# A change to a kernel

A Trainium2 kernel in raw Bass. Each change is traced through the code before it is run; then its result is given, and at the end why.

## The inputs

The reference program's inputs, by name, type and shape:

~~~text
r_dense_x: float32 [2048, 128]
ids: int32 [2048, 26]
tbl_0: float32 [12500, 128]
tbl_1: float32 [1250, 128]
tbl_2: float32 [12500, 128]
tbl_3: float32 [125000, 128]
tbl_4: float32 [12500, 128]
tbl_5: float32 [12500, 128]
tbl_6: float32 [1000, 128]
tbl_7: float32 [12500, 128]
tbl_8: float32 [1000, 128]
tbl_9: float32 [1250, 128]
tbl_10: float32 [12500, 128]
tbl_11: float32 [1000, 128]
tbl_12: float32 [1000, 128]
tbl_13: float32 [1000, 128]
tbl_14: float32 [1000, 128]
tbl_15: float32 [1250, 128]
tbl_16: float32 [1250, 128]
tbl_17: float32 [1250, 128]
tbl_18: float32 [1250, 128]
tbl_19: float32 [1250, 128]
tbl_20: float32 [1250, 128]
tbl_21: float32 [1000, 128]
tbl_22: float32 [1000, 128]
tbl_23: float32 [1250, 128]
tbl_24: float32 [1000, 128]
tbl_25: float32 [1000, 128]
W_top1: float32 [479, 512]
b_top1: float32 [512]
W_top2: float32 [512, 256]
b_top2: float32 [256]
W_top3: float32 [256, 1]
~~~

## The kernel

This version passes the check below. Lines that stand in the diff are not repeated here, as marked.

~~~python
from contextlib import ExitStack
import numpy as np
import concourse.bass as bass
from concourse import mybir
from concourse.alu_op_type import AluOpType as ALU
ACT = mybir.ActivationFunctionType
F32 = mybir.dt.float32
F32R = mybir.dt.float32r
I32 = mybir.dt.int32
P = 128
B = 2048
# ... lines 12 to 20 stand in the diff
GATHERED = [f for f in range(F) if f not in ONE_HOT]
NO, NG = len(ONE_HOT), len(GATHERED)
# ... lines 23 to 28 stand in the diff
GROUP = 4
# ... lines 30 to 55 stand in the diff
        def sb(name, shape, dt=F32):
            return ctx.enter_context(nc.sbuf_tensor(name, shape, dt))
        def pb(name, shape):
            return ctx.enter_context(nc.psum_tensor(name, shape, F32))
        def sem(name):
# ... lines 61 to 70 stand in the diff
        warm = sb("warm", [P, 1])
        ident = sb("ident", [P, P])
        lower = sb("lower", [P, PK, PK])
        zs = sb("zs", [P, GS, Q])
        packed = [sb(f"packed{t}", [P, PK, NF]) for t in range(CT)]
        zt = sb("zt", [P, NZ + 1, CS])
        h1 = sb("h1", [P, T1, CS])
        h2 = sb("h2", [P, T2, CS])
        w1 = sb("w1", [P, NZ + 1, H1])
        w2 = sb("w2", [P, T1, H2])
        cols = sb("cols", [P, T1 + T2 + T2])
        y = sb("y", [P, TILES])
        stage = [b[:, a:a + n, :].rearrange("p a s -> p (a s)").rearrange("p (k d) -> p k d", k=KT)
# ... lines 84 to 97 stand in the diff
        s_raw = [sem(f"s_raw{j}") for j in range(NO)]
        s_w = sem("s_w")
        s_cols = sem("s_cols")
        s_out = sem("s_out")
        s_ident = sem("s_ident")
        s_const = sem("s_const")
        s_own = sem("s_own")
        s_high = sem("s_high")
        s_low = sem("s_low")
        s_unit = sem("s_unit")
        s_unit_used = sem("s_unit_used")
        s_tr = sem("s_tr")
        s_lk = sem("s_lk")
        s_turned = sem("s_turned")
        s_xdense = sem("s_xdense")
        s_gpart = sem("s_gpart")
        s_zero = sem("s_zero")
        s_zs = sem("s_zs")
        s_pack1 = sem("s_pack1")
        s_packed = sem("s_packed")
        s_ztps = sem("s_ztps")
# ... lines 119 to 193 stand in the diff
        @block.gpsimd
        def _(pool):
            def gather(n, g):
                for r in GROUPS[g]:
                    pool.indirect_dma_start(
                        rows[n % ROW_BUFS][:, r, :], None, t_[f"tbl_{GATHERED[r]}"],
                        bass.IndirectOffsetOnAxis(ap=gather_ids[:, n, r:r + 1], axis=0)
                    ).then_inc(s_rows[n % ROW_BUFS][g], 16)
            pool.iota(own_i[:, :], pattern=[[1, KT]], base=0, channel_multiplier=KT).then_inc(s_const, 1)
            pool.memset(ident[:, :], 0.0).then_inc(s_ident, 1)
            pool.memset(lower[:, :, :], 1.0).then_inc(s_const, 1)
            pool.wait_ge(s_ident, 1)
            pool.affine_select(out=ident[:, :], in_=ident[:, :], compare_op=ALU.not_equal, fill=1.0,
                               base=0, pattern=[[-1, P]], channel_multiplier=1).then_inc(s_ident, 1)
            pool.wait_ge(s_const, 2)
# ... lines 209 to 303 stand in the diff
                               ps_zt[0:ZT[-1][1], FULL * P:(FULL + 1) * P]).then_inc(s_zt, 1)
            def relu1(m, j):
                act.wait_ge(s_mlp, m * MLP_USES + j + 1)
                nc.scalar.activation(h1[:, j, :], mlp_bank(j)[:, 0:CS], ACT.Relu, bias=cols[:, j:j + 1]
                                     ).then_inc(s_act, 1)
            def relu2(m, j):
                act.wait_ge(s_mlp, m * MLP_USES + T1 + j + 1)
                nc.scalar.activation(h2[:, j, :], mlp_bank(T1 + j)[:, 0:CS], ACT.Relu,
                                     bias=cols[:, T1 + j:T1 + j + 1]).then_inc(s_act, 1)
            def keep_y(m):
                act.wait_ge(s_mlp, m * MLP_USES + MLP_USES)
                nc.scalar.copy(y[:, m * CT:(m + 1) * CT], mlp_bank(T1 + T2)[:, 0:CT]).then_inc(s_act, 1)
            def last_relu1(t, j):
                act.wait_ge(s_mlp, last(t) + j + 1)
                nc.scalar.activation(h1[:, j, t * P:(t + 1) * P], last1_bank(t, j), ACT.Relu, bias=cols[:, j:j + 1]
                                     ).then_inc(s_act, 1)
            def last_relu2(t, j):
                act.wait_ge(s_mlp, last(t) + T1 + j + 1)
                nc.scalar.activation(h2[:, j, t * P:(t + 1) * P], last2_bank(t, j), ACT.Relu,
# ... lines 323 to 401 stand in the diff
                for k in range(KT):
                    pe.wait_ge(s_unit, k + 1)
# ... lines 404 to 465 stand in the diff
                    pe.wait_ge(s_zt, m * CT + CT)
                    pe.wait_ge(s_densez, m * 16 + 16)
                if j >= 2:
                    pe.wait_ge(s_act, m * MLP_USES + j - 1)
                elif j == 0 and m > 0:
                    pe.wait_ge(s_act, m * MLP_USES)
                for k in range(NZ + 1):
                    r = ZT[k][1] if k < NZ else D
                    i = nc.tensor.matmul(mlp_bank(j)[:, 0:CS], w1[0:r, k, j * P:(j + 1) * P], zt[0:r, k, :],
                                         start=(k == 0), stop=(k == NZ))
                i.then_inc(s_mlp, 1)
            def layer2(m, j):
                pe.wait_ge(s_act, m * MLP_USES + T1)
                for k in range(T1):
                    i = nc.tensor.matmul(mlp_bank(T1 + j)[:, 0:CS], w2[:, k, j * P:(j + 1) * P], h1[:, k, :],
                                         start=(k == 0), stop=(k == T1 - 1))
                i.then_inc(s_mlp, 1)
            def layer3(m):
                pe.wait_ge(s_act, m * MLP_USES + T1 + T2)
                for t in range(CT):
                    for k in range(T2):
                        i = nc.tensor.matmul(mlp_bank(T1 + T2)[:, t:t + 1], h2[:, k, t * P:(t + 1) * P],
                                             cols[:, T1 + T2 + k:T1 + T2 + k + 1], start=(k == 0), stop=(k == T2 - 1))
# ... lines 489 to 496 stand in the diff
                    pe.wait_ge(s_act, last(t) + 1)
                for k in range(NZ + 1):
                    r = ZT[k][1] if k < NZ else D
                    i = nc.tensor.matmul(last1_bank(t, j), w1[0:r, k, j * P:(j + 1) * P], zt[0:r, k, t * P:(t + 1) * P],
                                         start=(k == 0), stop=(k == NZ))
                i.then_inc(s_mlp, 1)
            def last2(t, j):
                pe.wait_ge(s_act, last(t) + T1)
                for k in range(T1):
                    i = nc.tensor.matmul(last2_bank(t, j), w2[:, k, j * P:(j + 1) * P], h1[:, k, t * P:(t + 1) * P],
                                         start=(k == 0), stop=(k == T1 - 1))
                i.then_inc(s_mlp, 1)
            def last3():
                for t in range(CT):
                    pe.wait_ge(s_act, last(t + 1))
                    for k in range(T2):
                        i = nc.tensor.matmul(last3_bank()[:, t:t + 1], h2[:, k, t * P:(t + 1) * P],
                                             cols[:, T1 + T2 + k:T1 + T2 + k + 1], start=(k == 0), stop=(k == T2 - 1))
# ... lines 515 to 595 stand in the diff
                last2(1, j)
            last3()
def pair_row(a, b):
    f, g = min(a, b), max(a, b)
    return f * NF - f * (f + 1) // 2 + (g - f - 1)
def kernel(**inputs):
    import concourse.bacc as bacc
    from concourse.bass_utils import run_bass_kernel_spmd
    nc = bacc.Bacc("TRN2", target_bir_lowering=False, num_devices=1)
    x = {name: np.ascontiguousarray(a) for name, a in inputs.items()}
    slots = [(i, k) if i < k else (NF - 1 - i, NF - k) for k in range(1, PK + 1) for i in range(NF)]
    perm = [pair_row(ORDER[f], ORDER[g]) for f, g in slots] + list(range(PAIRS, PAIRS + D))
    arrays = {name: x[name] for name in ["W_top2"] + [f"tbl_{f}" for f in GATHERED]}
    for f in ONE_HOT:
        arrays[f"tbl_{f}"] = np.concatenate([x[f"tbl_{f}"], np.zeros((KT * P - ROWS, D), np.float32)])
    arrays["w1"] = x["W_top1"][perm]
    arrays["cols"] = np.ascontiguousarray(np.concatenate(
        [x["b_top1"].reshape(T1, P), x["b_top2"].reshape(T2, P), x["W_top3"].reshape(T2, P)]).T)
# ... lines 614 to 621 stand in the diff
    build(nc, t_, out)
    r = run_bass_kernel_spmd(nc, [{f"in_{n}": a for n, a in arrays.items()}], core_ids=[0])
    return r.results[0]["out_y"]
~~~

## The check

Each version is built for the chip and then run in the instruction-level simulator with its race detector on. The run must end, and the outputs must be finite and agree with the reference within bounds. A version can fail by a data race, a semaphore race, a deadlock, NaN or inf, wrong values, a read of memory that it has not written, or a refusal by the build. The simulator fills memory that was never written with NaN and refuses most reads of bytes that still belong to an earlier tile.

## Change 1, to the kernel above

~~~diff
--- before.py
+++ after.py
@@ -12,9 +12,6 @@
 D = 128
 F = 26
 TILES = B // P
-CT = 2
-CHUNKS = TILES // CT
-CS = CT * P
 Q = 32
 QUADS = P // Q
 ONE_HOT = [6, 8, 11, 12, 13, 14, 21, 22, 24, 25]
@@ -23,6 +20,14 @@
 ROWS = 1000
 KT = 8
 assert ROWS <= KT * P
+WIDE = (2, 4, 4, 4, 2)
+CHUNKS = len(WIDE)
+FROM = [sum(WIDE[:k]) for k in range(CHUNKS + 1)]
+XT = max(WIDE)
+assert FROM[-1] == TILES
+N = XT * P
+STEPS = [(k, i) for k in range(CHUNKS) for i in range(NO * WIDE[k] // XT)]
+STEP0 = [STEPS.index((k, 0)) for k in range(CHUNKS)] + [len(STEPS)]
 DENSE = 26
 ORDER = GATHERED + [DENSE] + ONE_HOT
 NF = F + 1
@@ -30,26 +35,40 @@
 GROUPS = [list(range(g, min(g + GROUP, NG))) for g in range(0, NG, GROUP)]
 NGR = len(GROUPS)
 GS = NF - 1
-ROW_BUFS = 3
+ROW_BUFS = 2
 PK = (NF - 1) // 2
 PAIRS = PK * NF
 ZT = [(s, min(P, PAIRS - s)) for s in range(0, PAIRS, P)]
 NZ = len(ZT)
 FULL = sum(n == P for _, n in ZT)
+CT = 2
+CS = CT * P
+MLPS = TILES // CT
 H1, H2 = 512, 256
 T1, T2 = H1 // P, H2 // P
 MLP_USES = T1 + T2 + 1
-LP = NO // 2
+assert PAIRS == NF * (NF - 1) // 2 and NO % 2 == 0
+RING = KT
+USE = 2
 LB = 3
-RING = 8
-UNITS = LP * KT
-USE = 2
-assert PAIRS == NF * (NF - 1) // 2 and NO % 2 == 0 and RING == KT and KT % USE == 0
-CUT = (0, 4, NO)
+IDS = 4
 PARTS = 2
-LEAD = (0, 2, 8, 14, 20)
 SPLIT = list(range(2, NO)) + [0, 1]
-LAST = (CHUNKS - 1) * MLP_USES
+LAST = (MLPS - 1) * MLP_USES
+def released():
+    use, half = "use", "half"
+    r = [(use, 0), (use, 2), (use, 8), (use, 14), (use, 20), (half, 1), (use, 28)]
+    for k in range(1, CHUNKS):
+        a, e = FROM[k], STEP0[k]
+        per = KT // USE
+        if k > 1:
+            r.append((half, (a - 1) * PARTS + 1))
+        r.append((use, (e + 4) * per))
+        if k + 1 < CHUNKS:
+            r += [(use, (e + 6) * per), (use, (e + 8) * per), (use, (e + 10) * per), (half, (a + 1) * PARTS + 1),
+                  (half, (a + 2) * PARTS + 1), (half, (a + 2) * PARTS + 2)]
+    assert len(r) == TILES * 2
+    return r
 def build(nc, t_, out):
     ctx = ExitStack()
     with ctx:
@@ -61,10 +80,10 @@
             return ctx.enter_context(nc.semaphore(name))
         gather_ids = sb("gather_ids", [P, TILES, NG], I32)
         rows = [sb(f"rows{b}", [P, NG, D]) for b in range(ROW_BUFS)]
-        xt = sb("xt", [P, CS, NF])
+        xt = sb("xt", [P, N, NF])
         dense_x = sb("dense_x", [P, CS])
-        ids = [sb(f"ids{h}", [P, CUT[h + 1] - CUT[h], CS], I32) for h in range(2)]
-        onehot = sb("onehot", [P, RING, 2, CS], F32R)
+        ids = [sb(f"ids{b}", [P, N], I32) for b in range(IDS)]
+        onehot = sb("onehot", [P, RING, N], F32R)
         table = sb("table", [P, NO, 2, KT, D], F32R)
         own_i = sb("own_i", [P, KT], I32)
         own = sb("own", [P, KT])
@@ -84,14 +103,13 @@
                  for b, a, n in ((h1, 0, T1), (zt, 0, NZ + 1), (w1, 0, 2), (w1, 2, 2), (w2, 0, T1))]
         RAWS = len(stage) - 2
         raw = [stage[j] if j < 2 else stage[2 + (j - 2) % RAWS] for j in range(NO)]
-        ps_lk = [pb(f"ps_lk{i}", [P, 2, CS]) for i in range(LB)]
-        ps_tr = pb("ps_tr", [P, 512])
+        ps_lk = [pb(f"ps_lk{i}", [P, N]) for i in range(LB)]
+        ps_tr = pb("ps_tr", [P, GROUP * P])
         ps_gram = pb("ps_gram", [P, Q, Q])
         ps_mlp = pb("ps_mlp", [P, 512])
         ps_zt = pb("ps_zt", [P, 512])
         s_gids = sem("s_gids")
-        s_ids = [sem(f"s_ids{h}") for h in range(2)]
-        s_ids_a = sem("s_ids_a")
+        s_ids = [sem(f"s_ids{b}") for b in range(IDS)]
         s_densex = sem("s_densex")
         s_densez = sem("s_densez")
         s_rows = [[sem(f"s_rows{b}_{g}") for g in range(NGR)] for b in range(ROW_BUFS)]
@@ -119,75 +137,86 @@
         s_zt = sem("s_zt")
         s_mlp = sem("s_mlp")
         s_act = sem("s_act")
-        s_carrier = {e: sem(f"s_carrier_{e}") for e in ("dve", "pool", "sp")}
-        def bank(c, i):
-            return ps_lk[(c * LP + i) % LB]
+        s_carrier = {e: sem(f"s_carrier_{e}") for e in ("dve", "sp")}
+        def chunk_of(n):
+            return max(k for k in range(CHUNKS) if FROM[k] <= n)
+        def slot(n):
+            a = (n - FROM[chunk_of(n)]) * P
+            return slice(a, a + P)
         def mlp_bank(n):
             return (ps_mlp, ps_zt)[n % 2]
         def last(t):
             return LAST + t * (T1 + T2)
         def last1_bank(t, j):
-            return ps_lk[j][:, 0, 0:P] if j < LB else (ps_lk[0][:, 1, 0:P], ps_mlp[:, 0:P])[t]
+            return ps_lk[j][:, 0:P] if j < LB else (ps_lk[0][:, CS:CS + P], ps_mlp[:, 0:P])[t]
         def last2_bank(t, j):
-            return ((ps_mlp, ps_zt)[j][:, 0:P], ps_lk[j][:, 1, 0:P])[t]
+            return ((ps_mlp, ps_zt)[j][:, 0:P], ps_lk[j][:, CS:CS + P])[t]
         def last3_bank():
-            return ps_lk[2][:, 0, :]
+            return ps_lk[2][:, 0:CT]
         block = ctx.enter_context(nc.Block())
         @block.sync
         def _(sp):
-            def load_first_ids():
-                sp.dma_start(ids[0][:, 0:2, :].rearrange("p a s -> p (a s)"),
-                             t_["ids_onehot"][0:1, 0:2 * CS].to_broadcast([P, 2 * CS])).then_inc(s_ids_a, 16)
-                sp.dma_start(ids[0][:, 2:CUT[1], :].rearrange("p a s -> p (a s)"),
-                             t_["ids_onehot"][0:1, 2 * CS:CUT[1] * CS].to_broadcast([P, (CUT[1] - 2) * CS])
-                             ).then_inc(s_ids[0], 16)
-            def load_ids(c, h):
-                if c > 0:
-                    sp.wait_ge(s_unit, (c - 1) * UNITS + CUT[h + 1] // 2 * KT)
+            def load_ids(e):
+                if e >= IDS:
+                    sp.wait_ge(s_unit, (e - IDS + 1) * KT)
                     sp.sem_inc(s_carrier["sp"], 1)
-                sp.dma_start(ids[h][:, :, :].rearrange("p a s -> p (a s)"),
-                             t_["ids_onehot"][c:c + 1, CUT[h] * CS:CUT[h + 1] * CS].to_broadcast(
-                                 [P, (CUT[h + 1] - CUT[h]) * CS])
-                             ).then_inc(s_ids[h], 16)
-            def load_dense_x(c):
-                if c > 0:
-                    sp.wait_ge(s_xdense, c)
+                sp.dma_start(ids[e % IDS][:, :], t_["ids_onehot"][e:e + 1, :].to_broadcast([P, N])
+                             ).then_inc(s_ids[e % IDS], 16)
+            def load_dense_x(m):
+                if m > 0:
+                    sp.wait_ge(s_xdense, m)
                     sp.sem_inc(s_carrier["sp"], 1)
-                sp.dma_start(dense_x[:, :], t_["dense"][:, c * CS:(c + 1) * CS]).then_inc(s_densex, 16)
-            def load_dense_z(c):
-                if c > 0:
-                    sp.wait_ge(s_mlp, (c - 1) * MLP_USES + T1)
+                sp.dma_start(dense_x[:, :], t_["dense"][:, m * CS:(m + 1) * CS]).then_inc(s_densex, 16)
+            def load_dense_z(m):
+                if m > 0:
+                    sp.wait_ge(s_mlp, (m - 1) * MLP_USES + T1)
                     sp.sem_inc(s_carrier["sp"], 1)
-                sp.dma_start(zt[:, NZ, :], t_["dense"][:, c * CS:(c + 1) * CS]).then_inc(s_densez, 16)
+                sp.dma_start(zt[:, NZ, :], t_["dense"][:, m * CS:(m + 1) * CS]).then_inc(s_densez, 16)
             def load_raw(j):
                 if j >= 2 + RAWS:
                     sp.wait_ge(s_low, j - RAWS - 2 + 1)
                 sp.dma_start(raw[j][:, :, :], t_[f"tbl_{ONE_HOT[j]}"].rearrange("(p k) d -> p k d", k=KT)
                              ).then_inc(s_raw[j], 16)
             sp.dma_start(gather_ids[:, :, :], t_["ids_gather"].rearrange("p (t f) -> p t f", t=TILES)).then_inc(s_gids, 16)
-            load_first_ids()
-            for j in range(4):
-                load_raw(j)
-            load_ids(0, 1)
-            for j in range(4, NO):
+            load_ids(0)
+            load_raw(0)
+            load_raw(1)
+            load_ids(1)
+            load_raw(2)
+            load_raw(3)
+            load_ids(2)
+            load_raw(4)
+            load_ids(3)
+            for j in range(5, NO):
                 load_raw(j)
             load_dense_x(0)
-            for h in range(2):
-                load_ids(1, h)
+            load_ids(4)
+            load_ids(5)
             sp.dma_start(cols[:, :], t_["cols"]).then_inc(s_cols, 16)
+            load_ids(6)
+            load_ids(7)
             sp.wait_ge(s_low, NO)
+            sp.sem_inc(s_carrier["sp"], 1)
             load_dense_z(0)
             sp.dma_start(w1[:, 0:FULL, :], t_["w1"][0:FULL * P, :].rearrange("(k p) n -> p k n", p=P)).then_inc(s_w, 16)
             sp.dma_start(w1[0:ZT[-1][1], FULL, :], t_["w1"][FULL * P:PAIRS, :]).then_inc(s_w, 16)
             sp.dma_start(w1[:, NZ, :], t_["w1"][PAIRS:PAIRS + D, :]).then_inc(s_w, 16)
             sp.dma_start(w2[:, :, :], t_["W_top2"].rearrange("(k p) n -> p k n", p=P)).then_inc(s_w, 16)
             load_dense_x(1)
-            for c in range(1, CHUNKS):
-                if c + 1 < CHUNKS:
-                    for h in range(2):
-                        load_ids(c + 1, h)
-                    load_dense_x(c + 1)
-                load_dense_z(c)
+            load_ids(8)
+            for k in range(1, CHUNKS - 1):
+                e, m = STEP0[k], FROM[k] // CT
+                for i in range(4, 14):
+                    load_ids(e + i)
+                    if i == 5:
+                        load_dense_x(m + 1)
+                    elif i == 9:
+                        load_dense_x(m + 2)
+                    elif i == 10:
+                        load_dense_z(m)
+                load_dense_z(m + 1)
+            load_ids(STEP0[-1] - 1)
+            load_dense_z(MLPS - 1)
             sp.wait_ge(s_act, LAST + CT * (T1 + T2) + 1)
             sp.dma_start(out.rearrange("(p t) o -> p (t o)", t=TILES), y[:, :]).then_inc(s_out, 16)
             sp.wait_ge(s_out, 16)
@@ -209,95 +238,99 @@
             pool.affine_select(out=lower[:, :, :], in_=lower[:, :, :], compare_op=ALU.is_gt, fill=0.0,
                                base=1, pattern=[[1, PK], [-1, PK]], channel_multiplier=0).then_inc(s_const, 1)
             pool.wait_ge(s_gids, 16)
-            for n in range(TILES):
-                for h in range(2):
-                    b = n * PARTS + h
-                    if 0 < b < len(LEAD):
-                        pool.wait_ge(s_unit_used, LEAD[b])
-                    elif b >= len(LEAD):
-                        pool.wait_ge(s_gpart, max(b - 2 * PARTS, 0) + 1)
-                    gather(n, 2 * h)
-                    gather(n, 2 * h + 1)
+            for b, (what, count) in enumerate(released()):
+                if count > 0:
+                    pool.wait_ge(s_unit_used if what == "use" else s_gpart, count)
+                gather(b // 2, 2 * (b % 2))
+                gather(b // 2, 2 * (b % 2) + 1)
         @block.vector
         def _(dve):
-            def make_units(c, lo, hi):
-                for u in range(lo, hi):
-                    i, k = divmod(u, KT)
-                    h = 0 if 2 * i < CUT[1] else 1
-                    if k == 0 and c == 0 and i < 2:
-                        dve.wait_ge((s_ids_a, s_ids[0])[i], 16)
-                    elif k == 0 and 2 * i in CUT:
-                        dve.wait_ge(s_ids[h], c * 16 + 16)
-                    if u % USE == 0 and c * UNITS + u >= RING:
-                        dve.wait_ge(s_unit_used, (c * UNITS + u - RING) // USE + 1)
-                    nc.vector.tensor_scalar(onehot[:, u % RING, :, :], ids[h][:, 2 * i - CUT[h]:2 * i + 2 - CUT[h], :],
-                                            own[:, k:k + 1], None, ALU.is_equal).then_inc(s_unit, 1)
-            def pack(c, t):
-                dve.wait_ge(s_gpart, (c * CT + t + 1) * PARTS)
-                if c * CT + t > 0:
-                    dve.wait_ge(s_packed, c * CT + t)
+            def make_units(e):
+                dve.wait_ge(s_ids[e % IDS], (e // IDS + 1) * 16)
+                for k in range(KT):
+                    if k % USE == 0 and e > 0:
+                        dve.wait_ge(s_unit_used, ((e - 1) * KT + k) // USE + 1)
+                    nc.vector.tensor_scalar(onehot[:, k, :], ids[e % IDS][:, :], own[:, k:k + 1], None, ALU.is_equal
+                                            ).then_inc(s_unit, 1)
+            def low(n):
+                j = SPLIT[n]
+                dve.wait_ge(s_high, n + 1)
+                nc.vector.tensor_tensor(table[:, j, 1, :, :], raw[j][:, :, :],
+                                        table[:, j, 0, :, :].bitcast(F32), ALU.subtract).then_inc(s_low, 1)
+            def pack(n):
+                dve.wait_ge(s_gpart, (n + 1) * PARTS)
+                if n > 0:
+                    dve.wait_ge(s_packed, n)
                     dve.sem_inc(s_carrier["dve"], 1)
                 nc.vector.transpose(zs[:, :, :], ps_gram[:, :, 0:GS].rearrange("p s g -> p g s")).then_inc(s_zs, 1)
-                dve.wait_ge(s_zs, c * CT + t + 1)
-                if c > 0:
-                    dve.wait_ge(s_ztps, (c - 1) * CT + t + 1)
-                nc.vector.tensor_copy(packed[t][:, :, :], zs[:, GS - 1:GS - 1 - PK:-1, NF - 1::-1][:, :, 0:NF]
+                dve.wait_ge(s_zs, n + 1)
+                if n >= CT:
+                    dve.wait_ge(s_ztps, n - CT + 1)
+                nc.vector.tensor_copy(packed[n % CT][:, :, :], zs[:, GS - 1:GS - 1 - PK:-1, NF - 1::-1][:, :, 0:NF]
                                       ).then_inc(s_pack1, 1)
-                dve.wait_ge(s_pack1, c * CT + t + 1)
+                dve.wait_ge(s_pack1, n + 1)
                 dve.sem_inc(s_carrier["dve"], 1)
-                nc.vector.copy_predicated(packed[t][:, :, 0:PK], lower[:, :, :].bitcast(I32), zs[:, 0:PK, 0:PK]
+                nc.vector.copy_predicated(packed[n % CT][:, :, 0:PK], lower[:, :, :].bitcast(I32), zs[:, 0:PK, 0:PK]
                                           ).then_inc(s_packed, 1)
             nc.vector.memset(ps_gram[:, :, :], 0.0).then_inc(s_zero, 1)
             dve.wait_ge(s_const, 1)
             nc.vector.tensor_copy(own[:, :], own_i[:, :]).then_inc(s_own, 1)
             dve.wait_ge(s_own, 1)
             dve.sem_inc(s_carrier["dve"], 1)
-            def low(n):
-                j = SPLIT[n]
-                dve.wait_ge(s_high, n + 1)
-                nc.vector.tensor_tensor(table[:, j, 1, :, :], raw[j][:, :, :],
-                                        table[:, j, 0, :, :].bitcast(F32), ALU.subtract).then_inc(s_low, 1)
-            make_units(0, 0, KT)
-            for i in range(1, LP):
+            make_units(0)
+            for i in range(1, NO // 2):
                 low(2 * i - 2)
                 low(2 * i - 1)
-                make_units(0, i * KT, (i + 1) * KT)
+                make_units(i)
             low(NO - 2)
             low(NO - 1)
             dve.wait_ge(s_const, 3)
-            make_units(1, 0, 2 * KT)
-            pack(0, 0)
-            make_units(1, 2 * KT, 4 * KT)
-            pack(0, 1)
-            for c in range(1, CHUNKS - 1):
-                make_units(c, 4 * KT, UNITS)
-                make_units(c + 1, 0, 2 * KT)
-                pack(c, 0)
-                make_units(c + 1, 2 * KT, 4 * KT)
-                pack(c, 1)
-            make_units(CHUNKS - 1, 4 * KT, UNITS)
-            for t in range(CT):
-                pack(CHUNKS - 1, t)
+            dve.sem_inc(s_carrier["dve"], 1)
+            e = STEP0[1]
+            make_units(e)
+            pack(0)
+            make_units(e + 1)
+            make_units(e + 2)
+            pack(1)
+            for k in range(1, CHUNKS - 1):
+                a, e, f = FROM[k], STEP0[k], STEP0[k + 1]
+                for i in range(e + (3 if k == 1 else 4), f + 1):
+                    make_units(i)
+                pack(a)
+                pack(a + 1)
+                make_units(f + 1)
+                make_units(f + 2)
+                pack(a + 2)
+                make_units(f + 3)
+                pack(a + 3)
+            make_units(STEP0[-1] - 1)
+            pack(TILES - 2)
+            pack(TILES - 1)
         @block.scalar
         def _(act):
             def high(n):
                 j = SPLIT[n]
                 act.wait_ge(s_raw[j], 16)
                 nc.scalar.copy(table[:, j, 0, :, :], raw[j][:, :, :]).then_inc(s_high, 1)
-            def evac_pair(c, i):
-                act.wait_ge(s_unit_used, (c * UNITS + (i + 1) * KT) // USE)
-                nc.scalar.copy(xt[:, :, NG + 1 + 2 * i:NG + 3 + 2 * i].rearrange("p s f -> p f s"), bank(c, i)[:, :, :]
-                               ).then_inc(s_lk, 1)
-            def evac_dense(c):
-                act.wait_ge(s_densex, (c + 1) * 16)
-                nc.scalar.copy(xt[:, :, NG], dense_x[:, :]).then_inc(s_xdense, 1)
-            def evac_group(c, t, g):
-                act.wait_ge(s_tr, (c * CT + t) * NGR + g + 1)
-                n, a = len(GROUPS[g]), GROUPS[g][0]
-                nc.scalar.copy(xt[:, t * P:(t + 1) * P, a:a + n].rearrange("p s f -> p f s"),
-                               ps_tr[:, 0:n * P].rearrange("p (f s) -> p f s", f=n)).then_inc(s_turned, 1)
-            def evac_zt(c, t):
-                act.wait_ge(s_ztps, c * CT + t + 1)
+            def evac(e):
+                k, i = STEPS[e]
+                act.wait_ge(s_unit_used, (e + 1) * KT // USE)
+                if WIDE[k] == XT:
+                    nc.scalar.copy(xt[:, :, NG + 1 + i], ps_lk[e % LB][:, :]).then_inc(s_lk, 1)
+                else:
+                    nc.scalar.copy(xt[:, 0:CS, NG + 1 + 2 * i:NG + 3 + 2 * i].rearrange("p s f -> p f s"),
+                                   ps_lk[e % LB][:, :].rearrange("p (f s) -> p f s", f=2)).then_inc(s_lk, 1)
+            def evac_dense(m):
+                act.wait_ge(s_densex, (m + 1) * 16)
+                nc.scalar.copy(xt[:, slot(m * CT).start:slot(m * CT + 1).stop, NG], dense_x[:, :]).then_inc(s_xdense, 1)
+            def evac_group(n, g):
+                act.wait_ge(s_tr, n * NGR + g + 1)
+                w, a = len(GROUPS[g]), GROUPS[g][0]
+                nc.scalar.copy(xt[:, slot(n), a:a + w].rearrange("p s f -> p f s"),
+                               ps_tr[:, 0:w * P].rearrange("p (f s) -> p f s", f=w)).then_inc(s_turned, 1)
+            def evac_zt(n):
+                t = n % CT
+                act.wait_ge(s_ztps, n + 1)
                 nc.scalar.copy(zt[:, 0:FULL, t * P:(t + 1) * P],
                                ps_zt[:, 0:FULL * P].rearrange("p (k s) -> p k s", k=FULL))
                 nc.scalar.copy(zt[0:ZT[-1][1], FULL, t * P:(t + 1) * P],
@@ -323,79 +356,118 @@
                                      bias=cols[:, T1 + j:T1 + j + 1]).then_inc(s_act, 1)
             act.wait_ge(s_own, 1)
             nc.scalar.activation(warm[:, :], own[:, 0:1], ACT.Identity)
-            for n in range(2):
+            for n in range(3):
                 high(n)
-            high(2)
-            for i in range(LP):
-                evac_pair(0, i)
+            for i in range(NO // 2):
+                evac(i)
                 if i < NGR:
-                    evac_group(0, 0, i)
-                if i < LP - 2:
+                    evac_group(0, i)
+                if i < NO // 2 - 2:
                     high(2 * i + 3)
                     high(2 * i + 4)
-                elif i == LP - 2:
+                elif i == NO // 2 - 2:
                     high(NO - 1)
                     evac_dense(0)
-            evac_group(0, 1, 0)
-            evac_group(0, 1, 1)
-            evac_group(0, 1, 2)
-            evac_group(0, 1, 3)
+            for g in range(NGR):
+                evac_group(1, g)
             act.wait_ge(s_cols, 16)
-            for c in range(1, CHUNKS):
-                act.wait_ge(s_gpart, c * CT * PARTS)
-                evac_pair(c, 0)
-                evac_zt(c - 1, 0)
-                evac_group(c, 0, 0 if c == 1 else 3)
-                evac_pair(c, 1)
-                if c > 1:
-                    keep_y(c - 2)
-                evac_dense(c)
-                evac_zt(c - 1, 1)
-                evac_pair(c, 2)
-                if c == 1:
-                    evac_group(c, 0, 1)
-                evac_pair(c, 3)
-                evac_pair(c, 4)
-                if c == 1:
-                    evac_group(c, 0, 2)
-                relu1(c - 1, 0)
-                if c == 1:
-                    evac_group(c, 0, 3)
-                evac_group(c, 1, 0)
-                relu1(c - 1, 1)
-                evac_group(c, 1, 1)
-                relu1(c - 1, 2)
-                if c == CHUNKS - 1:
-                    break
-                evac_group(c, 1, 2)
-                relu1(c - 1, 3)
-                evac_group(c, 1, 3)
-                relu2(c - 1, 0)
-                if c + 1 < CHUNKS:
-                    evac_group(c + 1, 0, 0)
-                    evac_group(c + 1, 0, 1)
-                relu2(c - 1, 1)
-                if c + 1 < CHUNKS:
-                    evac_group(c + 1, 0, 2)
-            c = CHUNKS - 1
-            relu1(c - 1, 3)
-            relu2(c - 1, 0)
-            relu2(c - 1, 1)
-            evac_zt(c, 0)
-            keep_y(c - 1)
+            for k in range(1, CHUNKS - 1):
+                a, e, m = FROM[k], STEP0[k], FROM[k] // CT
+                act.wait_ge(s_gpart, a * PARTS)
+                evac(e)
+                if k > 1:
+                    evac_group(a, 2)
+                evac_zt(a - 2)
+                evac(e + 1)
+                if m > 1:
+                    keep_y(m - 2)
+                evac_dense(m)
+                evac(e + 2)
+                if k > 1:
+                    evac_group(a, 3)
+                evac_zt(a - 1)
+                evac(e + 3)
+                if k == 1:
+                    evac_group(a, 0)
+                    evac_group(a, 1)
+                evac(e + 4)
+                if k == 1:
+                    evac_group(a, 2)
+                    evac_group(a, 3)
+                relu1(m - 1, 0)
+                evac_dense(m + 1)
+                evac(e + 5)
+                if k > 1:
+                    evac_group(a + 1, 0)
+                relu1(m - 1, 1)
+                evac(e + 6)
+                evac_group(a + 1, 0 if k == 1 else 1)
+                evac(e + 7)
+                if k == 1:
+                    evac_group(a + 1, 1)
+                relu1(m - 1, 2)
+                evac(e + 8)
+                evac_group(a + 1, 2)
+                evac(e + 9)
+                evac_group(a + 1, 3)
+                relu1(m - 1, 3)
+                relu2(m - 1, 0)
+                evac_group(a + 2, 0)
+                relu2(m - 1, 1)
+                evac_group(a + 2, 1)
+                evac_zt(a)
+                evac_zt(a + 1)
+                evac_group(a + 2, 2)
+                keep_y(m - 1)
+                relu1(m, 0)
+                evac_group(a + 2, 3)
+                relu1(m, 1)
+                relu1(m, 2)
+                evac_group(a + 3, 0)
+                relu1(m, 3)
+                evac_group(a + 3, 1)
+                evac_group(a + 3, 2)
+                relu2(m, 0)
+                evac_group(a + 3, 3)
+                relu2(m, 1)
+                evac_group(a + 4, 0)
+                evac_group(a + 4, 1)
+            a, e, m = TILES - 2, STEP0[-2], MLPS - 1
+            act.wait_ge(s_gpart, a * PARTS)
+            evac(e)
+            evac_group(a, 2)
+            evac_zt(a - 2)
+            evac(e + 1)
+            keep_y(m - 2)
+            evac_dense(m)
+            evac(e + 2)
+            evac_group(a, 3)
+            evac_zt(a - 1)
+            evac(e + 3)
+            evac(e + 4)
+            relu1(m - 1, 0)
+            evac_group(a + 1, 0)
+            relu1(m - 1, 1)
+            evac_group(a + 1, 1)
+            relu1(m - 1, 2)
+            relu1(m - 1, 3)
+            relu2(m - 1, 0)
+            relu2(m - 1, 1)
+            evac_zt(a)
+            keep_y(m - 1)
             for j in range(T1):
                 last_relu1(0, j)
-            evac_group(c, 1, 2)
-            evac_group(c, 1, 3)
+            evac_group(a + 1, 2)
+            evac_group(a + 1, 3)
             for j in range(T2):
                 last_relu2(0, j)
-            evac_zt(c, 1)
+            evac_zt(a + 1)
             for j in range(T1):
                 last_relu1(1, j)
             for j in range(T2):
                 last_relu2(1, j)
             act.wait_ge(s_mlp, LAST + CT * (T1 + T2) + 1)
-            nc.scalar.copy(y[:, c * CT:TILES], last3_bank()[:, 0:CT]).then_inc(s_act, 1)
+            nc.scalar.copy(y[:, m * CT:TILES], last3_bank()).then_inc(s_act, 1)
         @block.tensor
         def _(pe):
             def lookup_first():
@@ -404,62 +476,69 @@
                     for j in range(2):
                         if k == 0:
                             pe.wait_ge(s_raw[j], 16)
-                        m = nc.tensor.matmul(bank(0, 0)[:, j, :], raw[j][:, k, :], onehot[:, k, j, :].bitcast(F32),
+                        m = nc.tensor.matmul(ps_lk[0][:, j * CS:(j + 1) * CS], raw[j][:, k, :],
+                                             onehot[:, k, j * CS:(j + 1) * CS].bitcast(F32),
                                              start=(k == 0 and j == 0), stop=(k == KT - 1), skip_group_check=True)
                     if k % USE == USE - 1:
                         m.then_inc(s_unit_used, 1)
-            def lookup(c, i):
-                if c * LP + i >= LB:
-                    pe.wait_ge(s_lk, c * LP + i - LB + 1)
-                if c * LP + i <= LP:
+            def lookup(e):
+                c, i = STEPS[e]
+                if e >= LB:
+                    pe.wait_ge(s_lk, e - LB + 1)
+                if e <= STEP0[1]:
                     pe.wait_ge(s_low, 2 * i if i > 0 else NO)
                 for k in range(KT):
-                    u = i * KT + k
                     if c == 0:
-                        pe.wait_ge(s_unit, u + 1)
+                        pe.wait_ge(s_unit, e * KT + k + 1)
                     elif k % (KT // 2) == 0:
-                        pe.wait_ge(s_unit, c * UNITS + u + KT // 2)
-                    for j in range(2):
+                        pe.wait_ge(s_unit, e * KT + k + KT // 2)
+                    if WIDE[c] == XT:
                         for part in range(2):
-                            m = nc.tensor.matmul(bank(c, i)[:, j, :], table[:, 2 * i + j, part, k, :],
-                                                 onehot[:, u % RING, j, :], start=(k == 0 and j == 0 and part == 0),
-                                                 stop=(k == KT - 1 and part == 1), skip_group_check=True)
+                            m = nc.tensor.matmul(ps_lk[e % LB][:, :], table[:, i, part, k, :], onehot[:, k, :],
+                                                 start=(k == 0 and part == 0), stop=(k == KT - 1 and part == 1))
+                    else:
+                        for j in range(2):
+                            for part in range(2):
+                                m = nc.tensor.matmul(ps_lk[e % LB][:, j * CS:(j + 1) * CS], table[:, 2 * i + j, part, k, :],
+                                                     onehot[:, k, j * CS:(j + 1) * CS],
+                                                     start=(k == 0 and j == 0 and part == 0),
+                                                     stop=(k == KT - 1 and part == 1), skip_group_check=True)
                     if k % USE == USE - 1:
                         m.then_inc(s_unit_used, 1)
-            def turn(c, t, g):
-                n = c * CT + t
+            def turn(n, g):
                 if n * NGR + g > 0:
                     pe.wait_ge(s_turned, n * NGR + g)
                 pe.wait_ge(s_rows[n % ROW_BUFS][g], (n // ROW_BUFS + 1) * (16 * len(GROUPS[g])))
                 for k, r in enumerate(GROUPS[g]):
                     i = nc.tensor.transpose(ps_tr[:, k * P:(k + 1) * P], rows[n % ROW_BUFS][:, r, :], ident[:, :])
                 i.then_inc(s_tr, 1)
-            def gram(c, t, part):
+            def gram(n, part):
                 if part == 0:
-                    pe.wait_ge(s_lk, (c + 1) * LP)
-                    pe.wait_ge(s_turned, (c * CT + t + 1) * NGR)
-                    pe.wait_ge(s_xdense, c + 1)
-                    if c * CT + t > 0:
-                        pe.wait_ge(s_zs, c * CT + t)
+                    pe.wait_ge(s_lk, STEP0[chunk_of(n) + 1])
+                    pe.wait_ge(s_turned, (n + 1) * NGR)
+                    pe.wait_ge(s_xdense, n // CT + 1)
+                    if n > 0:
+                        pe.wait_ge(s_zs, n)
                     else:
                         pe.wait_ge(s_zero, 1)
                 for s in range(part * (Q // PARTS), (part + 1) * (Q // PARTS)):
                     for q in range(QUADS):
-                        x = t * P + q * Q + s
+                        x = slot(n).start + q * Q + s
                         i = nc.tensor.matmul(ps_gram[q * Q:q * Q + GS, s, 0:GS], xt[:, x, 0:GS],
                                              xt[:, x, 1:NF], start=True, stop=True)
                 i.then_inc(s_gpart, 1)
-            def turn_pairs(c, t):
-                pe.wait_ge(s_packed, c * CT + t + 1)
+            def turn_pairs(n):
+                m, t = divmod(n, CT)
+                pe.wait_ge(s_packed, n + 1)
                 if t > 0:
-                    pe.wait_ge(s_zt, c * CT + t)
-                    if c == CHUNKS - 1:
+                    pe.wait_ge(s_zt, n)
+                    if m == MLPS - 1:
                         pe.wait_ge(s_act, last(1))
-                elif c > 0:
-                    pe.wait_ge(s_act, (c - 1) * MLP_USES + T1 + T2)
+                elif m > 0:
+                    pe.wait_ge(s_act, (m - 1) * MLP_USES + T1 + T2)
                 flat = packed[t][:, :, :].rearrange("p k i -> p (k i)")
-                for k, (a, n) in enumerate(ZT):
-                    i = nc.tensor.transpose(ps_zt[0:n, k * P:(k + 1) * P], flat[:, a:a + n], ident[:, :])
+                for k, (a, w) in enumerate(ZT):
+                    i = nc.tensor.transpose(ps_zt[0:w, k * P:(k + 1) * P], flat[:, a:a + w], ident[:, :])
                 i.then_inc(s_ztps, 1)
             def layer1(m, j):
                 if j == 0:
@@ -489,8 +568,8 @@
                 i.then_inc(s_mlp, 1)
             def last1(t, j):
                 if j == 0:
-                    pe.wait_ge(s_zt, (CHUNKS - 1) * CT + t + 1)
-                    pe.wait_ge(s_densez, CHUNKS * 16)
+                    pe.wait_ge(s_zt, (MLPS - 1) * CT + t + 1)
+                    pe.wait_ge(s_densez, MLPS * 16)
                     if t > 0:
                         pe.wait_ge(s_act, last(t))
                 elif t == 0 and j == LB:
@@ -515,81 +594,120 @@
                 i.then_inc(s_mlp, 1)
             pe.wait_ge(s_ident, 2)
             lookup_first()
-            turn(0, 0, 0)
-            for i in range(1, LP):
-                lookup(0, i)
+            turn(0, 0)
+            for i in range(1, NO // 2):
+                lookup(i)
                 if i < NGR:
-                    turn(0, 0, i)
-            gram(0, 0, 0)
-            lookup(1, 0)
-            gram(0, 0, 1)
-            turn(0, 1, 0)
-            turn(0, 1, 1)
-            lookup(1, 1)
-            turn(0, 1, 2)
-            lookup(1, 2)
-            turn(0, 1, 3)
-            gram(0, 1, 0)
-            gram(0, 1, 1)
-            for c in range(1, CHUNKS):
-                turn_pairs(c - 1, 0)
-                if c == 1:
-                    turn(c, 0, 0)
-                else:
-                    turn(c, 0, 3)
-                    layer3(c - 2)
-                lookup(c, 3)
-                turn_pairs(c - 1, 1)
-                if c == 1:
-                    turn(c, 0, 1)
-                lookup(c, 4)
-                if c == 1:
-                    turn(c, 0, 2)
+                    turn(0, i)
+            e = STEP0[1]
+            gram(0, 0)
+            lookup(e)
+            gram(0, 1)
+            turn(1, 0)
+            turn(1, 1)
+            lookup(e + 1)
+            turn(1, 2)
+            lookup(e + 2)
+            turn(1, 3)
+            gram(1, 0)
+            gram(1, 1)
+            for k in range(1, CHUNKS - 1):
+                a, e, f, m = FROM[k], STEP0[k], STEP0[k + 1], FROM[k] // CT
+                if k > 1:
+                    turn(a, 2)
+                turn_pairs(a - 2)
+                if m > 1:
+                    layer3(m - 2)
+                lookup(e + 3)
+                if k > 1:
+                    turn(a, 3)
+                turn_pairs(a - 1)
+                if k == 1:
+                    turn(a, 0)
+                    turn(a, 1)
+                lookup(e + 4)
+                if k == 1:
+                    turn(a, 2)
+                    turn(a, 3)
                     pe.wait_ge(s_cols, 16)
                     pe.wait_ge(s_w, 16 * 4)
-                layer1(c - 1, 0)
-                if c == 1:
-                    turn(c, 0, 3)
-                gram(c, 0, 0)
-                if c + 1 < CHUNKS:
-                    lookup(c + 1, 0)
-                turn(c, 1, 0)
-                layer1(c - 1, 1)
-                turn(c, 1, 1)
-                layer1(c - 1, 2)
-                gram(c, 0, 1)
-                if c == CHUNKS - 1:
-                    break
-                turn(c, 1, 2)
-                layer1(c - 1, 3)
-                turn(c, 1, 3)
-                if c + 1 < CHUNKS:
-                    lookup(c + 1, 1)
-                layer2(c - 1, 0)
-                gram(c, 1, 0)
-                if c + 1 < CHUNKS:
-                    turn(c + 1, 0, 0)
-                    lookup(c + 1, 2)
-                    turn(c + 1, 0, 1)
-                layer2(c - 1, 1)
-                if c + 1 < CHUNKS:
-                    turn(c + 1, 0, 2)
-                gram(c, 1, 1)
-            c = CHUNKS - 1
-            layer1(c - 1, 3)
-            layer2(c - 1, 0)
-            layer2(c - 1, 1)
-            turn_pairs(c, 0)
-            layer3(c - 1)
+                layer1(m - 1, 0)
+                lookup(e + 5)
+                if k > 1:
+                    turn(a + 1, 0)
+                layer1(m - 1, 1)
+                lookup(e + 6)
+                turn(a + 1, 0 if k == 1 else 1)
+                lookup(e + 7)
+                if k == 1:
+                    turn(a + 1, 1)
+                layer1(m - 1, 2)
+                lookup(e + 8)
+                turn(a + 1, 2)
+                lookup(e + 9)
+                turn(a + 1, 3)
+                layer1(m - 1, 3)
+                gram(a, 0)
+                layer2(m - 1, 0)
+                turn(a + 2, 0)
+                gram(a, 1)
+                layer2(m - 1, 1)
+                turn(a + 2, 1)
+                gram(a + 1, 0)
+                turn_pairs(a)
+                gram(a + 1, 1)
+                lookup(f)
+                turn_pairs(a + 1)
+                turn(a + 2, 2)
+                layer3(m - 1)
+                layer1(m, 0)
+                turn(a + 2, 3)
+                layer1(m, 1)
+                gram(a + 2, 0)
+                lookup(f + 1)
+                layer1(m, 2)
+                turn(a + 3, 0)
+                gram(a + 2, 1)
+                layer1(m, 3)
+                turn(a + 3, 1)
+                lookup(f + 2)
+                turn(a + 3, 2)
+                layer2(m, 0)
+                turn(a + 3, 3)
+                layer2(m, 1)
+                turn(a + 4, 0)
+                gram(a + 3, 0)
+                turn(a + 4, 1)
+                gram(a + 3, 1)
+            a, e, m = TILES - 2, STEP0[-2], MLPS - 1
+            turn(a, 2)
+            turn_pairs(a - 2)
+            layer3(m - 2)
+            lookup(e + 3)
+            turn(a, 3)
+            turn_pairs(a - 1)
+            lookup(e + 4)
+            layer1(m - 1, 0)
+            gram(a, 0)
+            turn(a + 1, 0)
+            layer1(m - 1, 1)
+            turn(a + 1, 1)
+            layer1(m - 1, 2)
+            gram(a, 1)
+            layer1(m - 1, 3)
+            layer2(m - 1, 0)
+            layer2(m - 1, 1)
+            turn_pairs(a)
+            layer3(m - 1)
             for j in range(T1):
                 last1(0, j)
-            turn(c, 1, 2)
-            turn(c, 1, 3)
+            turn(a + 1, 2)
+            turn(a + 1, 3)
             for j in range(T2):
                 last2(0, j)
-            gram(c, 1, 0)
-            gram(c, 1, 1)
-            turn_pairs(c, 1)
+            gram(a + 1, 0)
+            gram(a + 1, 1)
+            turn_pairs(a + 1)
             for j in range(T1):
                 last1(1, j)
             for j in range(T2):
@@ -614,8 +732,8 @@
     ids = x["ids"].reshape(P, TILES, F)
     arrays["dense"] = np.ascontiguousarray(x["r_dense_x"].reshape(P, TILES, D).transpose(2, 1, 0)).reshape(D, B)
     arrays["ids_gather"] = np.ascontiguousarray(ids[:, :, GATHERED]).reshape(P, TILES * NG)
-    arrays["ids_onehot"] = np.ascontiguousarray(
-        ids[:, :, ONE_HOT].reshape(P, CHUNKS, CT, NO).transpose(1, 3, 2, 0)).reshape(CHUNKS, NO * CS)
+    arrays["ids_onehot"] = np.concatenate(
+        [np.ascontiguousarray(ids[:, FROM[k]:FROM[k + 1], ONE_HOT].transpose(2, 1, 0)).reshape(-1, N) for k in range(CHUNKS)])
     t_ = {n: nc.dram_tensor(f"in_{n}", a.shape, mybir.dt.from_np(a.dtype), kind="ExternalInput").ap()
           for n, a in arrays.items()}
     out = nc.dram_tensor("out_y", (B, 1), F32, kind="ExternalOutput").ap()
~~~

### Trace

1. Hunks in order.
- Constants: CT and CS move; CHUNKS becomes `len(WIDE)`; WIDE, FROM, XT, N, STEPS, STEP0, MLPS, IDS and `released()` appear; ROW_BUFS goes from 3 to 2; LP, UNITS, CUT and LEAD go.
- Buffers: `xt`, `ids`, `onehot`, `ps_lk` and `s_ids` are reshaped; `s_ids_a` and the pool carrier go.
- Helpers: `chunk_of`, `slot` and the last-layer banks.
- SP: id, dense and raw load order.
- Pool: gather waits.
- DVE: `make_units(e)`, `pack(n)` and their order.
- ACT: `evac` and its order.
- PE: `lookup`, `turn`, `gram`, `turn_pairs` and their order.
- Host: `ids_onehot` rows.

2. Constants. FROM=[0,2,6,10,14,16]; steps per chunk are 5,10,10,10,5; STEP0=[0,5,15,25,35,40]; MLPS=8, LAST=49. Host: chunk 0 gives (10,2,128), five rows of two features × 256; a wide chunk gives ten rows of 512. The 40 rows match STEPS and both `evac` branches.

3. SBUF bytes per partition: gather_ids 1024, rows 16384, xt 55296, dense_x 1024, ids 8192, onehot 16384, table 81920, own_i+own+warm 68, ident 512, lower 676, zs 3328, packed 2808, zt 4096, h1 4096, h2 2048, w1 8192, w2 4096, cols 32, y 64. The sum is 210240. The Trainium skill's SBUF page leaves about 208 KiB after the DMA scratch. It fits with about 2,600 left, enough for small padding. PSUM: 3+1+2+1+1 = 8 banks, and N=512 fp32 is exactly one bank.

4. Ids. `load_ids(e)` waits for `(e - IDS + 1) * KT`, so step e−4's units are finished. SP issues 0–8, then e+4..e+13: 9–18, 19–28, 29–38, then 39. All 40 occur once. Each slot's semaphore has one load in flight, since units e−4 waited for the earlier load. No intermediate-count hazard.

5. Onehot. Slot k of step e is rewritten after `((e - 1) * KT + k) // USE + 1`. For e=1,k=0 that is 1, the pair (0,1) of step 0; for e=39,k=6 it is 156, step 38's last pair. PE waits e·8+4, then e·8+8. DVE makes 0–4, 5, 6–7, 8–15, 16–17, 18, 19–25, and so on to 39, each once and in order.

6. Start-up: can the raw loads block? `load_raw(9)` needs s_low 5 and precedes `load_ids(4)`. DVE runs lows 0–7 before `make_units(4)`. Low 4 needs high 4, which ACT issues after evac(0), and low 7 needs high 7, after evac(2), fed by lookup(2) with s_low 4 and units 2. No need for ids 4 there. lookup(5) has i=0 and waits NO, so the whole table exists. zt is loaded after s_low 10, behind evac(0) and lookup_first.

7. Row buffers, now two: does any gather overwrite rows not yet turned? List length is 7+7+8+8+2=32.
- Tile 2: half 0 waits use 20 (lookup 4), after turn(0,1); half 1 waits gpart 1, after turn(0,3).
- Tile 3: use 28 (lookup 6) follows turn(1,1); use 36 (lookup 8) follows turn(1,3).
- Tile 4: use 44 (lookup 10) and use 52 (lookup 12) follow turn(2,3).
- Tile 5: use 60 (lookup 14) follows turn(3,1); gpart 7 follows turn(3,3).
- Tile 6: gpart 9 and 10 follow turn(4,1) and turn(4,3).
- Tile 7: gpart 11 follows turn(5,1); use 76 (lookup 18) follows turn(5,3).
- Tile 9: use 100 (lookup 24) follows turn(7,1), after lookup 21; gpart 15 follows turn(7,3).
- Tile 15: gpart 27 and use 156 follow turn(13,1) and turn(13,3).

The Trainium skill's TensorE page has matmuls complete in program order, so these counts suffice. Each gather's release also precedes its turn on PE: turn(6,0) stands after gram(4,0), turn(14,0) after gram(12,0).

8. xt reuse. The `evac` calls of chunk k start with `act.wait_ge(s_gpart, a * PARTS)`: 4, 12, 20, 28, all earlier grams. Suspicion: `evac_group(a + 4, 0)` writes slot 0 before that wait, since slot(6) equals slot(2). It waits for turn(6,0), which PE issues after gram(2,1), and PE completes in order. The same holds for groups (6,1), (10,0..1) and (14,0..1). Slots 2 and 3 are fully written in chunk 1 by `evac_dense(m + 1)`, groups of tiles 4 and 5, and 512-wide evacs. No unwritten column.

9. Lookup banks. lookup(e) waits s_lk e−2, meaning evac(e−3). lookup(18) needs evac(15), which needs gpart 12; gram(5,1) ends k=1 on PE, so it is available. lookup(8) needs evac(5), which needs gpart 4, also earlier.

10. A middle trip, k=1, for cycles. PE gram(2,0) needs s_lk 15, s_turned 12, xdense 2. ACT reaches evac(14) after relu1(0,2), whose layer1(0,2) precedes lookup(13). layer1(0,3) needs only s_act 2. gram(3,0) needs pack(2), which follows units 15; ids 15 needs units 11 and dense_x(3), whose release is evac_dense(2), after relu1(0,0). All precede. lookup(16) needs units 16 after pack(3), and gram(3,1) precedes. turn(5,1) needs group (5,0), behind relu1(1,2); layer1(1,2) stands earlier. turn(6,0) needs group (5,3), behind relu2(1,0); layer2(1,0) stands earlier.

11. MLP banks. turn_pairs(2) into ps_zt waits s_act 6, relu2(0,1). layer3(0) uses ps_mlp; layer1(1,0) waits s_act 7, keep_y(0), and ACT puts that after evac_zt(3), which needs turn_pairs(3), earlier on PE. layer1(1,1) on ps_zt follows s_zt 4. For k=2, turn_pairs(4) waits 13, and keep_y(1) follows evac(16) before relu1(2,0), with layer3(1) already issued. s_act order stays seven per pair.

12. Dense. dense_x loads 0 to 7: at k the pair m+1, m+2 with m=1,3,5, each behind s_xdense. dense_z(m) waits s_mlp (m−1)·7+4: z(2) waits 11, layer1(1,3), which needs lookup 16 and ids 16, already issued. z(7) waits 46, layer1(6,3), before last1. No cycle.

13. k=3 repeats k=2 with base 10. Last trip: a=14, e=35. units 39 follow pack(13); lookup(39) precedes gram(14,0), which needs s_lk 40 and xdense 8. last1 banks therefore hold evacuated data. `ps_lk[0][:, CS:CS + P]` is the former second half. last3 writes two columns and ACT copies two into y[14:16]; keep_y covers 0–6.

14. Operands. Narrow `evac` pairs [2,256] with [2,256]; wide, 512 with 512. The wide matmul has start only at k=0, part 0, in one 512-column bank, the moving limit. The narrow form keeps one start per bank, and j=1 finds cleared bits. Removed names have no use in printed lines.

15. No fault stands. The riskiest access is the early `evac_group(a + 4, 0)` into slot 0, closed by s_tr from a turn issued after gram(a,1). Next are the two row buffers, closed by the counts in step 7. The forecast is a pass, with residual risk in the long interleaving.

Verdict before the run: it passes the check (chance of passing: 85 in 100).

### Result

The version passed the check. It also gave the right result on a Trainium2 chip.

## Why change 1 passed

A near version failed with a data race:

~~~text
RaceCondition: Single-core race (core 0)
READ(ids2) without proper synchronization with prior op WRITE(ids2) that updates s_ids2 to 96, but this READ only waited on s_ids2 >= 80. The prior op is SDMA packets on HWDGE queue of SP (qSPDynamicHW) engines 0,1,2,3,4,5,6,7,8,9,10,11,12,13,14,15 (#46 on engine 0).
Prior Instruction I-155 :  SP DMACopy out=[dt.int32@ids2_set:[[512, 128], [1, 512]]] in=[dt.int32@in_ids_onehot_set+11264:[[0, 128], [1, 512]]] queue=qSPDynamicHW mode=Copy oob_is_err=True cce_op=AluOpType.bypass single_packet=False ant_dge_precooked=True  update:S[s_ids2]+=16
[cut]
~~~

From that version to this one:

~~~diff
--- before.py
+++ after.py
@@ -295,5 +295,5 @@
             for k in range(1, CHUNKS - 1):
                 a, e, f = FROM[k], STEP0[k], STEP0[k + 1]
-                for i in range(e + 3, f + 1):
+                for i in range(e + (3 if k == 1 else 4), f + 1):
                     make_units(i)
                 pack(a)
@@ -304,7 +304,4 @@
                 make_units(f + 3)
                 pack(a + 3)
-                if k + 2 < CHUNKS:
-                    make_units(f + 4)
-                    make_units(f + 5)
             make_units(STEP0[-1] - 1)
             pack(TILES - 2)
~~~

The fragile place is the DVE order of `make_units`: each of the 40 steps must be made exactly once, because SP takes `s_unit` as the release of an id buffer: `sp.wait_ge(s_unit, (e - IDS + 1) * KT)`.

In this version iteration k=1 makes 8–15, 16, 17 and 18. Iteration k=2 (e=15) starts at `e + (3 if k == 1 else 4)` = 19, and the same line gives 29 at k=3. The 3 is right at k=1, since of chunk 1's steps only 5, 6 and 7 precede it.

The near version made 19 and 20 at the end of k=1 (`make_units(f + 4)`, `make_units(f + 5)`, f=15). It then ran `range(e + 3, f + 1)` from 18, so 18, 19 and 20 came twice.

The first pass through step 18 brings `s_unit` to 152, which is what `load_ids(22)` waits for. The message's write, source offset 11264 = 22·512, raises `s_ids2` to 96. The reader waited for 80, the value for step 18 in slot 2 ((18 // 4 + 1) · 16). The reading instruction is not printed, but only `make_units(18)` waits for 80 on `s_ids2`, and the write is released only after the first one's eight units are done, so the reader is the second `make_units(18)`.

The deciding rule comes from the code and the message: a buffer must not be read after the count that releases it, unless the reader has waited for the reload. No chip run of the near version is shown (not run).

The trace in hindsight. Step 5's PE waits `e·8+4, then e·8+8` hold only for chunks 1 to 4: in chunk 0 PE waits unit by unit, `e * KT + k + 1`. Step 5 decided the near version's risk: it lists "16–17, 18, 19–25", "each once and in order", which the code gives. Step 4 adds the id release that depends on it. Recounted: 210240 bytes, 32 gather entries, `use` 156 and `LAST` 49 all hold. The trace ranked the early `evac_group(a + 4, 0)` and the two row buffers as riskiest; those closings hold too. The passing run settles step 3's "enough for small padding", which was a guess since the padding is not printed, and it reported no deadlock in the interleaving of steps 10 to 12. The chip result is separate evidence.

To carry over. When a change reorders a producer whose running count releases buffers, list every index the producer makes across loop boundaries and check that each appears once, since a repeat reads a buffer already released.
